# First lead chunk loaded and split in two column halves, with the head matmuls, hi/lo splits and their semaphore counts rearranged to match

A Trainium2 kernel in raw Bass, reviewed for correctness before it was run.

## The reference

~~~python
import numpy as np
import jax
import jax.numpy as jnp
def _softmax(x, axis=-1):
    return jax.nn.softmax(x, axis=axis)
def _gelu(x):
    return jax.nn.gelu(x, approximate=True)
def _silu(x):
    return jax.nn.silu(x)
def _sigmoid(x):
    return jax.nn.sigmoid(x)
def _layernorm(x, axis=-1, eps=1e-05):
    m = jnp.mean(x, axis=axis, keepdims=True)
    v = jnp.var(x, axis=axis, keepdims=True)
    return (x - m) / jnp.sqrt(v + eps)
def _scatter_add(tgt, idx, src, axis=0):
    return tgt.at[idx].add(src)
def _segment_sum(src, seg, n):
    return jax.ops.segment_sum(src, seg, n)
kernel_name = 'mk_adaln_ffn_d1_seqx_r4_e369a4'
def setup_inputs(seed: int=0):
    np.random.seed(seed)
    _w = jnp.asarray
    def _rec_inputs():
        import jax
        import jax.numpy as jnp
        _rk = jax.random.key(seed)
        x = -0.000125 + 0.9999 * jax.random.normal(jax.random.fold_in(_rk, 1), (4, 512, 512), jnp.float32)
        _lenS = 512 - jax.random.randint(jax.random.fold_in(_rk, 7), (4,), 0, max(1, 512 // 4) + 1, jnp.int32)
        _lenS2 = 512 - jax.random.randint(jax.random.fold_in(_rk, 8), (4,), 0, max(1, 512 // 4) + 1, jnp.int32)
        itok_B_0_3 = jax.random.randint(jax.random.fold_in(_rk, 11), (4,), 0, 4, jnp.int32)
        return (x, itok_B_0_3)
    x, itok_B_0_3 = _rec_inputs()
    def _L0_cond_setup():
        import jax, jax.numpy as jnp
        import numpy as np
        B, S, D_IN, D_OUT, R, E = (8, 512, 512, 512, 16, 4)
        key = jax.random.key(seed)
        ks = jax.random.split(key, 7)
        x = jax.random.normal(ks[0], (B, S, D_IN), dtype=jnp.float32)
        W_base = jax.random.normal(ks[1], (D_OUT, D_IN), dtype=jnp.float32) * 0.02
        Wt = jax.random.normal(ks[2], (D_IN, D_IN), dtype=jnp.float32) * 0.02
        A = jax.random.normal(ks[3], (E, R, D_IN), dtype=jnp.float32) * 0.02
        B_w = jax.random.normal(ks[4], (E, D_OUT, R), dtype=jnp.float32) * 0.02
        Wp = jax.random.normal(ks[5], (D_OUT, D_OUT), dtype=jnp.float32) * 0.02
        scaling = jnp.ones((E,), dtype=jnp.float32)
        adapter_idx = jax.random.randint(ks[6], (B,), 0, E)
        return {'x': x, 'W_base': W_base, 'Wt': Wt, 'A': A, 'B_w': B_w, 'Wp': Wp, 'scaling': scaling, 'adapter_idx': adapter_idx}
    _L0_cond_all = _L0_cond_setup()
    _L0_cond_in = {k: v for k, v in _L0_cond_all.items() if k in ('W_base', 'Wt', 'A', 'B_w', 'Wp', 'scaling')}
    del _L0_cond_all
    def _L0_ffn_setup():
        import jax, jax.numpy as jnp
        import numpy as np
        HIDDEN = 512
        INTER = 352
        NUM_EXPERTS = 16
        TOP_K = 2
        BATCH, SEQ = (2, 512)
        key = jax.random.key(seed)
        ks = jax.random.split(key, 5)
        scale_h = 1.0 / np.sqrt(HIDDEN)
        scale_i = 1.0 / np.sqrt(INTER)
        return {'hidden_states': jax.random.normal(ks[0], (BATCH, SEQ, HIDDEN), jnp.float32), 'gate_w': jax.random.normal(ks[1], (NUM_EXPERTS, HIDDEN), jnp.float32) * scale_h, 'w_gate': jax.random.normal(ks[2], (NUM_EXPERTS, INTER, HIDDEN), jnp.float32) * scale_h, 'w_up': jax.random.normal(ks[3], (NUM_EXPERTS, INTER, HIDDEN), jnp.float32) * scale_h, 'w_down': jax.random.normal(ks[4], (NUM_EXPERTS, HIDDEN, INTER), jnp.float32) * scale_i}
    _L0_ffn_all = _L0_ffn_setup()
    _L0_ffn_in = {k: v for k, v in _L0_ffn_all.items() if k in ('gate_w', 'w_gate', 'w_up', 'w_down')}
    del _L0_ffn_all
    return {'x': x, 'itok_B_0_3': itok_B_0_3, 'L0_cond_W_base': _L0_cond_in['W_base'], 'L0_cond_Wt': _L0_cond_in['Wt'], 'L0_cond_A': _L0_cond_in['A'], 'L0_cond_B_w': _L0_cond_in['B_w'], 'L0_cond_Wp': _L0_cond_in['Wp'], 'L0_cond_scaling': _L0_cond_in['scaling'], 'L0_ffn_gate_w': _L0_ffn_in['gate_w'], 'L0_ffn_w_gate': _L0_ffn_in['w_gate'], 'L0_ffn_w_up': _L0_ffn_in['w_up'], 'L0_ffn_w_down': _L0_ffn_in['w_down']}
def reference(x, itok_B_0_3, L0_cond_W_base, L0_cond_Wt, L0_cond_A, L0_cond_B_w, L0_cond_Wp, L0_cond_scaling, L0_ffn_gate_w, L0_ffn_w_gate, L0_ffn_w_up, L0_ffn_w_down):
    import jax
    import jax.numpy as jnp
    def _L0_cond_ref(x, W_base, Wt, A, B_w, Wp, scaling, adapter_idx):
        import jax, jax.numpy as jnp
        import numpy as np
        B, S, D_IN, D_OUT, R, E = (8, 512, 512, 512, 16, 4)
        base = jnp.einsum('bsi,oi->bso', x, W_base)
        h = jnp.einsum('bsi,ji->bsj', x, Wt)
        Ab = A[adapter_idx]
        Bb = B_w[adapter_idx]
        sc = scaling[adapter_idx]
        z = jnp.einsum('bsj,brj->bsr', h, Ab)
        l = jnp.einsum('bsr,bor->bso', z, Bb)
        lora_out = jnp.einsum('bso,po->bsp', l, Wp) * sc[:, None, None]
        return base + lora_out
    def _L0_ffn_ref(hidden_states, gate_w, w_gate, w_up, w_down):
        import jax, jax.numpy as jnp
        import numpy as np
        HIDDEN = 512
        INTER = 352
        NUM_EXPERTS = 16
        TOP_K = 2
        BATCH, SEQ = (2, 512)
        B, S, H = hidden_states.shape
        E = gate_w.shape[0]
        x = hidden_states.reshape(-1, H)
        T = x.shape[0]
        logits = jnp.dot(x.astype(jnp.float32), gate_w.astype(jnp.float32).T)
        probs = jax.nn.softmax(logits, axis=-1)
        topk_w, topk_idx = jax.lax.top_k(probs, TOP_K)
        topk_w = topk_w / (jnp.sum(topk_w, axis=-1, keepdims=True) + 1e-20)
        combine = jnp.zeros((T, E), dtype=x.dtype).at[jnp.arange(T)[:, None], topk_idx].add(topk_w.astype(x.dtype))
        g = jnp.einsum('th,eih->tei', x, w_gate)
        u = jnp.einsum('th,eih->tei', x, w_up)
        h = jax.nn.silu(g) * u
        expert_out = jnp.einsum('tei,ehi->teh', h, w_down)
        y = jnp.einsum('te,teh->th', combine, expert_out)
        return y.reshape(B, S, H)
    x = x + _L0_ffn_ref(_L0_cond_ref(x, L0_cond_W_base, L0_cond_Wt, L0_cond_A, L0_cond_B_w, L0_cond_Wp, L0_cond_scaling, itok_B_0_3), L0_ffn_gate_w, L0_ffn_w_gate, L0_ffn_w_up, L0_ffn_w_down)
    return x
_drawn_inputs = setup_inputs
def setup_inputs(seed=0):
    import zlib
    import numpy as np
    out = dict(_drawn_inputs(seed))
    spreads = {'L0_cond_scaling': (1.0, 0.6)}
    factors = {'L0_cond_Wt': 4.124, 'L0_cond_A': 4.3, 'L0_cond_B_w': 4.162, 'L0_cond_Wp': 4.211}
    for name, (base, spread) in spreads.items():
        noise = np.random.default_rng([zlib.crc32(name.encode()), seed]).standard_normal(out[name].shape)
        drawn = base * np.exp(spread * noise) if base else spread * noise
        out[name] = jnp.asarray(drawn.astype(out[name].dtype))
    for name, factor in factors.items():
        out[name] = (out[name] * factor).astype(out[name].dtype)
    return out
~~~

## The kernel before

This version passed the check below.

Parts that the change does not touch are left out, as marked.

~~~python
from contextlib import ExitStack, contextmanager, nullcontext
import concourse.bass as bass
from concourse import mybir
P = 128
F32 = mybir.dt.float32
F32R = mybir.dt.float32r
BF16 = mybir.dt.bfloat16
I32 = mybir.dt.int32
U32 = mybir.dt.uint32
ALU = mybir.AluOpType
ACT = mybir.ActivationFunctionType
AX_X = mybir.AxisListType.X
NBATCH, SEQ, H = 4, 512, 512
NADAPT, RANK = 4, 16
NEXP, INTER, TOPK = 16, 352, 2
NTOK = NBATCH * SEQ
KH = H // P
RR = NADAPT * RANK
CH = NTOK // P
CPB = CH // NBATCH
NSEL = CH * TOPK
KI = -(-INTER // P)
ILAST = INTER - (KI - 1) * P
NTILE = (NTOK * TOPK + NEXP * (P - 1)) // P
NFULL = NTOK * TOPK // P
TQ = 48
GU = 2 * INTER
GUW = KH * GU
DW = KI * H
EW = GUW + DW
PARTS = {"gu": (0, GUW), "dn": (GUW, DW)}
G2 = 2 * NEXP
Z2 = 2 * RANK
WG = Z2 + G2
WIDE = WG + 32
ZK = 3 * Z2
TABS = 5
NRAW, NSPLIT = 2, 3
HEAD = KH * RR + KH // 2 * H
WARM = 256
N_WARM0 = 16
C_WORDS, C_LOAD, C_AT_BY, C_SPLIT = 8, 7, 9, 10
AT_TURN, AT_RANKS, AT_TABLES, AT_NEED, AT_X = (4, 0), (6, 2), (12, 3), (13, 0), (CH - 1, 2)
NYST = 4
NXG, NYS = 8, 4
N_PE, NXS = 7, 4
N_LEAD, N_COPY, N_SOON = 9, 5, 4
T_RETIRE = (NFULL + 3, NFULL + 9)
Q = 32
N_FREE = 3
N_EARLY, C_FLOOR, N_AHEAD = 2, 12, 5
C_SECOND, N_LATE = CH - 1, 3
ROW_GU, ROW_DN = 2816, 2048
W_NEW, W_SLOT = NEXP, 2 * NEXP
SKIP = 4096
C_ID, C_IQ, C_TOK, C_ADP, C_AT, C_BEF, C_TOP, C_RNK, C_SEL, C_SCL, C_GT, C_IDS, CW = (
# ... lines 57 to 59 left out
def build(nc, cst, rcst, lead, head, head2, wt, wpt, wb, xin, x, wall, out):
    with ExitStack() as ctx:
        def sem(name):
            return ctx.enter_context(nc.semaphore(name))
# ... lines 64 to 77 left out
        SLOT = EW * 4
        o_hi, o_lo, o_raw = 0, NSPLIT * SLOT, 2 * NSPLIT * SLOT
        o_b = o_raw + NRAW * SLOT
        B_SIZE = 36864
        o_c = o_b + B_SIZE
        C_SIZE = arena_size - o_c
# ... lines 84 to 117 left out
        chosen, so_far = [r_t(n, [P, NEXP, CH], BF16) for n in ("chosen", "so_far")]
        t2 = r_t("t2", [P, CH, NEXP], F32)
        sums = r_t("sums", [P, CH], F32)
        cc = [r_t(f"cc{i}", [P, CH], F32) for i in range(8)]
        slot_f, place_f, tile_f = [r_t(n, [P, NSEL], F32) for n in ("slot_f", "place_f", "tile_f")]
        slot_i, part_i = [r_t(n, [P, NSEL], I32) for n in ("slot_i", "part_i")]
        wd = r_t("wd", [P, 4, NEXP], F32)
        wc = [r_t(f"wc{i}", [P, 1], F32) for i in range(4)]
        rr = r_t("rr", [P, 2], F32)
        words_f = r_t("words_f", [P, 2], F32)
        r_b = region(o_b, B_SIZE - WARM * 2)
        x_st1 = r_b("x_st1", [P, KH, SEQ], F32)
        wbt_v, x_st = lead_sb[:, :, 0], [lead_sb[:, :, 1], x_st1[:], x_st2[:], x_st3[:]]
        q_stack = r_b("q_stack", [P, NBATCH, H], F32R)
        z_stack = r_b("z_stack", [P, NBATCH, SEQ], F32R)
        q_st = r_b("q_st", [P, H], F32R)
        p_sb = r_b("p_sb", [P, H], F32)
        q_sb = r_b("q_sb", [P, KH, RR], F32)
        q_pick = r_b("q_pick", [P, NBATCH, P], F32R)
        pick = r_b("pick", [P, NBATCH, 2, RANK], F32)
        mask, scaled = [r_b(n, [P, NBATCH], F32) for n in ("mask", "scaled")]
        r_y = region(o_b, KH * H * 4)
        y_st = [r_y(f"y_st{i}", [P, H], F32) for i in range(NYST)]
        r_y = region(o_b, KH * H * 4)
        r_e = region(o_b + KH * H * 4, 2 * KH * H * 4)
# ... lines 143 to 169 left out
        T_WORD, T_REX, NTAB = range(3)
        T_TILES, T_RUNS, T_NEED = NEXP, NEXP + 1, NEXP + 2
        toks = r_c("toks", [P, N_EARLY], F32)
        need = r_c("need", [1, N_EARLY], F32)
        tabs = r_c("tabs", [1, NTAB, TQ], I32)
        warm = region(o_b + B_SIZE - WARM * 2, WARM * 2)("warm", [P, WARM], BF16)
        first_silu = r_c("first_silu", [P, 1], F32)
        ident = cs[:, C_ID:C_ID + P]
        bank = [ctx.enter_context(nc.psum_tensor(f"bank{i}", [P, 512], F32)) for i in range(8)]
        qs_bank = [bank[i] for i in (4, 6, 4, 6)]
        lg_bank = [bank[i] for i in (6, 7, 4, 5)]
        g_ps = bank[4][:].rearrange("p (k b n) -> p k b n", k=KH, n=NEXP)
        y_dram = nc.dram_tensor("y_rows", [NTOK, H], F32, kind="Internal").ap()
        d_cst, d_rc = sem("d_cst"), sem("d_rc")
        v_gt, v_qsum, v_xhi = sem("v_gt"), sem("v_qsum"), sem("v_xhi")
        d_lead = [sem(f"d_lead{k}") for k in range(KH)]
        d_wt, d_wpt, d_wb = [[sem(f"d_{n}{i}") for i in range(2)] for n in ("wt", "wpt", "wb")]
        d_x = [[sem(f"d_x{b}_{i}") for i in range(2)] for b in range(NBATCH)]
        d_out = [sem(f"d_out{b}") for b in range(NBATCH)]
        d_y = [sem(f"d_y{i}") for i in range(NYST)]
        m_p, m_qt, m_q, m_qg, m_g, m_lt, m_lg, m_rk, m_tb = [
            sem("m_" + n) for n in ("p", "qt", "q", "qg", "g", "lt", "lg", "rk", "tb")]
        m_qs = sem("m_qs")
        m_y = sem("m_y")
        a_p, a_q, a_ghi, a_lt, a_exp = [sem("a_" + n) for n in ("p", "q", "ghi", "lt", "exp")]
        a_xhi, v_xlo = sem("a_xhi"), sem("v_xlo")
        a_whi, v_wlo = sem("a_whi"), sem("v_wlo")
        a_z, v_z, a_qs = sem("a_z"), sem("v_z"), sem("a_qs")
        a_y = sem("a_y")
# ... lines 199 to 208 left out
        v_chain = sem("v_chain")
        d_w = {part: sem(f"d_{part}") for part in PARTS}
        d_xs = [sem(f"d_xs{i}") for i in range(NXS)]
        v_xr = sem("v_xr")
        d_g = [sem(f"d_g{i}") for i in range(NXG)]
        d_s = [sem(f"d_s{i}") for i in range(NYS)]
        p_turn = sem("p_turn")
        a_gu, a_dn, v_gu, v_dn = sem("a_gu"), sem("a_dn"), sem("v_gu"), sem("v_dn")
        m_xt, m_ga, m_gu, m_ht, m_dn = [sem("m_" + n) for n in ("xt", "ga", "gu", "ht", "dn")]
        a_xt, v_xt, a_sg, v_h, a_ht, v_ht, a_ys = [
            sem(n) for n in ("a_xt", "v_xt", "a_sg", "v_h", "a_ht", "v_ht", "a_ys")]
        def x_halves(b, i):
            return KH * (b > 0) + 2 * max(b - 1, 0) + i
        X_ALL = x_halves(NBATCH, 0)
        blk = ctx.enter_context(nc.Block())
        @contextmanager
        def in_use(eng, count, t):
            if t < surely.get(eng.engine, NFULL):
                yield
            else:
                with eng.If(count > t):
                    yield
        surely = {}
        def gate_first(t):
            return t == 3 or t >= NFULL
        def go_on(eng, rest, count, t):
            if t >= NFULL:
                rest.enter_context(eng.If(count > t))
                surely[eng.engine] = t + 1
        def table(eng, row, at, least, most):
            cell = at if isinstance(at, bass.DynSlice) else slice(at, at + 1)
            return nc.values_load(tabs[0:1, row, cell], engines=[eng.engine], min_val=least, max_val=most,
                                  skip_runtime_bounds_check_because="made on the chip, from counts that the shapes bound")
        def tile_count(eng):
            eng.wait_ge(v_tab, 1)
            return table(eng, T_REX, T_TILES, NFULL, NTILE)
        def tile_word(eng, t):
            word = table(eng, T_WORD, t, 0, W_SLOT * NSPLIT - 1)
            run = eng.snap(word & (NEXP - 1))
            return run, eng.snap((word // W_NEW) & 1), eng.snap(((run + 1) & 1) * EW), eng.snap((word // W_SLOT) * EW)
        def x_rows(t):
            return bank[0][:] if t < N_PE else xt[t % 2][:]
        def load_part(e, part, ex, at):
            off, n = PARTS[part]
            e.dma_start(w_raw[:, bass.ds(at + off, n)], wall[bass.ds(ex, 1), :, off:off + n].rearrange("a p n -> p (a n)"),
                        max_dma_last_dim=ROW_GU if part == "gu" else ROW_DN).then_inc(d_w[part], 16)
        def split_weights(e, count, t, word, part, own, first=0):
            gu = part == "gu"
            off, n = PARTS[part]
            act = own is a_gu or own is a_dn
            if t == 0:
                if act:
                    e.wait_ge(d_w[part], 16)
                    e.wait_ge(v_xlo, X_ALL)
                else:
                    e.wait_ge(a_gu if gu else a_dn, 1)
                    e.wait_ge(m_g, 1)
                split_part(e, act, (NRAW - 1) * EW + off + first, off + first, n - first, own)
                return
            run, new, src, dst = word
            fresh = new > 0 if t < surely.get(e.engine, NFULL) else new * W_SLOT * 2 + count > W_SLOT * 2 + t
            with e.If(fresh):
                if act:
                    e.wait_ge(d_w[part], (run + 1) * 16)
                    if t < NSPLIT:
                        e.wait_ge(m_tb, 2)
                    else:
                        e.wait_ge(m_gu if gu else m_dn, t - 2)
                else:
                    e.wait_ge(a_gu if gu else a_dn, run + 1)
                split_part(e, act, src + off, dst + off, n, own)
        def split_part(e, act, src, dst, n, own):
            raw, hi = w_raw[:, bass.ds(src, n)], w_hi[:, bass.ds(dst, n)]
            if act:
                e.activation(hi, raw, ACT.Copy).then_inc(own, 1)
            else:
                e.tensor_tensor(w_lo[:, bass.ds(dst, n)], raw, hi, ALU.subtract).then_inc(own, 1)
        @blk.sync
        def _(e):
            def load(dst, src, s):
                e.dma_start(dst, src).then_inc(s, 16)
            halves = [slice(i * KH // 2, (i + 1) * KH // 2) for i in range(2)]
            def load_x(b):
                for i, half in enumerate(halves):
                    load(x_st[b][:, half], xin[b][:, half], d_x[b][i])
            for k in range(KH):
                load(lead_sb[:, k], lead[:, k], d_lead[k])
            load(head2_sb[:], head2, d_wpt[0])
            load(wpt_sb[:], wpt, d_wpt[1])
            load(cs[:], cst, d_cst)
            load(head_sb[:], head, d_wt[0])
            load(wb_sb[:, halves[0]], wb[:, halves[0]], d_wb[0])
            load(wt_sb[:], wt, d_wt[1])
            load(wb_sb[:, halves[1]], wb[:, halves[1]], d_wb[1])
            load_x(1)
            load_x(2)
            e.wait_ge(m_p, 2)
            load_x(3)
            load(rc[:], rcst, d_rc)
            for c in range(CH):
                if c < NBATCH:
                    rows = slice(c * SEQ, (c + 1) * SEQ)
                    e.dma_start(out[rows, :], x[rows, :]).then_inc(d_out[c], 16)
                if c == NBATCH:
                    rows = slice(C_FLOOR * P, NTOK)
                    e.dma_start(y_dram[rows, :], x[rows, :]).then_inc(d_fill, 16)
                if c == C_FLOOR:
                    e.wait_ge(d_fill, 16)
                e.wait_ge(a_y, c + 1)
                e.dma_start(y_dram[c * P:(c + 1) * P, :], y_st[c % NYST][:]).then_inc(d_y[c % NYST], 16)
                if c == C_SECOND:
                    e.wait_ge(v_w12, 1)
                    for part in PARTS:
                        e.wait_ge(d_w[part], 16)
                        load_part(e, part, table(e, T_REX, 1, 0, NEXP - 1), 0)
                if c == C_LOAD:
# ... lines 325 to 329 left out
            def later_weights(t):
                run, new, at, _ = tile_word(e, t)
                with e.If(new * SKIP + runs - run > SKIP + NRAW):
                    ex = table(e, T_REX, bass.ds(run + NRAW, 1), 0, NEXP - 1)
                    for part in PARTS:
                        e.wait_ge(v_gu if part == "gu" else v_dn, run + 1)
                        e.sem_inc(p_turn, 1)
                        e.wait_ge(d_w[part], (run + NRAW) * 16)
                        e.sem_inc(p_turn, 1)
                        load_part(e, part, ex, at)
# ... lines 340 to 362 left out
        def _(e):
            def k_sum(dst, pairs, first=True, last=True):
                for i, (a, b) in enumerate(pairs):
                    mm = e.matmul(dst, a, b, start=first and i == 0, stop=last and i == len(pairs) - 1)
                return mm
            def low_rank(dst, a, top, big, landed, k, first, last):
                e.wait_ge(landed[k // (KH // 2)], 16)
                rows = top[:, KH * RR + k * H:KH * RR + (k + 1) * H] if k < KH // 2 else big[:, k - KH // 2]
                return k_sum(dst, [(a[:, k], rows)], first=first, last=last)
            def b_pair(k):
                for half in range(2):
# ... lines 374 to 377 left out
                mm = low_rank(bank[5][0:RR, :], at_s, head_sb, wt_sb, d_wt, k, k == 0, k == KH - 1)
                if k == KH - 1:
                    mm.then_inc(m_p, 1)
                e.wait_ge(d_wb[k // (KH // 2)], 16)
                mm = k_sum(bank[5][RR:P, :], [(gt_s[:, k], wb_sb[:, k])], first=k == 0, last=k == KH - 1)
                if k == KH - 1:
                    mm.then_inc(m_p, 1)
            def keep_warm(n):
                for _ in range(n):
                    e.matmul(bank[7][:, 0:WARM], warm[:, 0:P], warm[:], start=True, stop=True)
            e.wait_ge(p_warm, 1)
            keep_warm(N_WARM0)
            def y_first(k, chunks):
                def add(c, x, w):
                    e.matmul(bank[c][:], x[:, 0, k, c * P:(c + 1) * P], w[:, k],
                             start=k == 0 and x is x_hi and w is w_base_hi, stop=False, skip_group_check=True)
                e.wait_ge(a_whi, k + 1)
                if k == 0:
                    e.wait_ge(v_xhi, 1)
                else:
                    e.wait_ge(a_xhi, k)
                for c in chunks:
                    add(c, x_hi, w_base_hi)
                e.wait_ge(v_wlo, k + 1)
                for c in chunks:
                    add(c, x_hi, w_base_lo)
                e.wait_ge(v_xlo, k + 1)
                for c in chunks:
                    add(c, x_lo, w_base_hi)
            def q_turn():
                e.wait_ge(d_cst, 16)
                e.wait_ge(v_qsum, 1)
                for k in range(KH):
                    mm = e.transpose(bank[7][:, k * RR:(k + 1) * RR], q_sum[:, k * P:(k + 1) * P], ident[0:RR, 0:RR])
                mm.then_inc(m_q, 1)
            def gate_b():
                e.wait_ge(v_q, 1)
                k_sum(bank[7][0:RR, KH * RR:KH * RR + NEXP], [(q_sb[:, k], gt_s[:, k, 0]) for k in range(KH)]).then_inc(m_qg, 1)
            def pick_rows(b):
# ... lines 417 to 419 left out
                if b >= 2:
                    e.wait_ge(a_qs, b - 1)
                e.matmul(qs_bank[b][:], q_pick[:, b], q_st[:], start=True, stop=True).then_inc(m_qs, 1)
            def gate_matrix():
                e.wait_ge(a_p, 1)
# ... lines 425 to 427 left out
                for h in range(KH):
                    mm = e.matmul(bank[4][:, h * P:(h + 1) * P], p_sb[:, h * P:(h + 1) * P],
                                  pick[:].rearrange("p b a n -> p (b a n)"), start=True, stop=True)
                mm.then_inc(m_g, 1)
            def logits(b):
                if b == 0:
                    e.wait_ge(v_glo, 1)
                    e.wait_ge(a_qs, NBATCH)
                if b == NBATCH - 1:
                    e.wait_ge(v_gpad, 2)
                g = [g_sb[:, k].rearrange("p b h n -> p (b h n)")[:, b * WG:b * WG + WIDE] for k in range(KH)]
                for i in range(2):
                    e.wait_ge(v_xlo, x_halves(b, i + 1) if b else KH)
                    mm = k_sum(lg_bank[b][0:WIDE, :], [(g[k], x[:, b, k]) for k in (2 * i, 2 * i + 1) for x in (x_hi, x_lo)],
                               first=i == 0, last=i == 1)
                mm.then_inc(m_lt, 1)
            def logits_turn():
                e.wait_ge(a_lt, NBATCH)
                e.wait_ge(a_z, 1)
                e.wait_ge(v_z, 1)
                for r in range(CPB):
                    mm = e.transpose(bank[6][:, r * P:(r + 1) * P], lt_sb[:, r * P:(r + 1) * P], ident)
                mm.then_inc(m_lg, 1)
            def y_base(c, ks):
                b, r = divmod(c, CPB)
                e.wait_ge(a_y, c - 3)
                for k in ks:
                    hi, lo = (v[:, b, k, r * P:(r + 1) * P] for v in (x_hi, x_lo))
                    e.wait_ge(v_xlo, x_halves(b, k // 2 + 1))
                    e.matmul(bank[c % 4][:], hi, w_base_hi[:, k], start=k == 0, stop=False, skip_group_check=True)
                    e.matmul(bank[c % 4][:], hi, w_base_lo[:, k], start=False, stop=False, skip_group_check=True)
                    e.matmul(bank[c % 4][:], lo, w_base_hi[:, k], start=False, stop=False, skip_group_check=True)
            def y_rank(c):
                b, r = divmod(c, CPB)
                e.wait_ge(a_qs, NBATCH)
                e.wait_ge(a_z, 2 * (b + 1))
                e.wait_ge(v_z, b + 1)
                e.matmul(bank[c % 4][:], z_stack[0:ZK, b, r * P:(r + 1) * P], q_stack[0:ZK, b],
                         start=False, stop=True, skip_group_check=True).then_inc(m_y, 1)
            def ranks():
                e.wait_ge(v_cho, 1)
                e.matmul(bank[6][:, 0:CH * NEXP], tri[:], chosen[:].rearrange("p n c -> p (n c)"), start=True, stop=False)
                e.wait_ge(v_per, 1)
                e.matmul(bank[6][:, 0:CH * NEXP], ones[:], so_far[:].rearrange("p n c -> p (n c)"), start=False, stop=True)
                e.matmul(bank[6][:, CH * NEXP:(CH + 1) * NEXP], ones[:], so_far[:, :, CH - 1], start=True, stop=True).then_inc(m_rk, 1)
            def words_turn():
                e.wait_ge(v_wd, 1)
# ... lines 475 to 487 left out
                mm.then_inc(m_tb, 1)
            def x_turn(e, count, t):
                with in_use(e, count, t):
                    e.wait_ge(d_g[t % NXG], 16 * (t // NXG + 1))
                    if t == 0:
                        e.wait_ge(a_y, CH - NYST + 1)
                    if t >= 1:
                        e.wait_ge(v_xt, t)
                    for k in range(KH):
                        rows = xg[t % NXG][:].rearrange("p (r k) -> p k r", k=KH)[:, k]
                        mm = e.transpose(bank[0][:, k * P:(k + 1) * P], rows, ident)
                    mm.then_inc(m_xt, 1)
            y_first(0, range(NYST))
            y_first(1, range(NYST))
            y_first(2, (0, 1))
            b_pair(0)
            b_pair(1)
            y_first(2, (2, 3))
            q_turn()
            e.wait_ge(v_gt, 1)
            a_gate_pair(0)
            a_gate_pair(1)
            pick_rows(0)
            pick_rows(1)
            gate_b()
# ... lines 513 to 515 left out
            a_gate_pair(3)
            y_first(3, (0,))
            gate_matrix()
            y_first(3, (1, 2, 3))
            for b in range(NBATCH):
                logits(b)
            for c in range(NYST):
                y_rank(c)
            for c in range(NYST, CH):
                for k in range(KH):
                    if (c, k) == AT_TURN:
# ... lines 527 to 621 left out
                        h_turn(t - 1)
                    if t + 1 < N_PE:
                        x_turn(e, count, t + 1)
                    if t < NTILE:
                        gate_up(t)
                    if t + 1 < NTILE:
                        words[t + 1] = tile_word(e, t + 1)
                    if t >= 2:
                        down(t - 1)
        @blk.scalar
        def _(e):
            halves = [slice(i * KH // 2, (i + 1) * KH // 2) for i in range(2)]
            for k in range(KH):
                e.wait_ge(d_lead[k], 16)
                e.activation(w_base_hi[:, k], wbt_v[:, k], ACT.Copy).then_inc(a_whi, 1)
                if k > 0:
                    e.activation(x_hi[:, 0, k], x_st[0][:, k], ACT.Copy).then_inc(a_xhi, 1)
            e.wait_ge(m_qt, 2)
            e.activation(q_sum[:], bank[6][RR:P, :], ACT.Copy).then_inc(a_q, 1)
            e.wait_ge(d_cst, 16)
            e.wait_ge(v_qsum, 1)
            e.activation(q_st[0:RR], q_sum[:], ACT.Copy, scale=cs[0:RR, C_SCL:C_SCL + 1]).then_inc(a_q, 1)
            def x_split(b, i):
                e.wait_ge(d_x[b][i], 16)
                e.activation(x_hi[:, b, halves[i]], x_st[b][:, halves[i]], ACT.Copy).then_inc(a_xhi, 1)
            def q_out(b):
                e.wait_ge(m_qs, b + 1)
                e.activation(q_stack[0:ZK, b], qs_bank[b][0:ZK], ACT.Copy).then_inc(a_qs, 1)
            def logits_out(b):
                e.wait_ge(m_lt, b + 1)
                e.activation(lt_sb[b * G2:(b + 1) * G2], lg_bank[b][Z2:WG], ACT.Copy).then_inc(a_lt, 1)
            def z_out(b):
                e.activation(z_stack[0:Z2, b], lg_bank[b][0:Z2], ACT.Copy).then_inc(a_z, 1)
                e.wait_ge(a_z, 2 * b + 1)
                e.activation(z_stack[2 * Z2:ZK, b], z_stack[0:Z2, b], ACT.Copy).then_inc(a_z, 1)
            def y_stage(c):
                e.wait_ge(m_y, c + 1)
                if c >= NYST:
                    e.wait_ge(d_y[c % NYST], 16 * (c // NYST))
                e.activation(y_st[c % NYST][:], bank[c % 4][:], ACT.Copy).then_inc(a_y, 1)
            def x_evac(t):
                with in_use(e, count, t):
# ... lines 664 to 667 left out
                    if t >= 2:
                        e.wait_ge(m_gu, t - 1)
                    e.activation(xt_hi[t % 2][:], x_rows(t), ACT.Copy).then_inc(a_xt, 1)
            for b in range(3):
                q_out(b)
            x_split(1, 0)
            q_out(3)
            e.wait_ge(m_p, 2)
            e.activation(p_sb[:], bank[5][:], ACT.Copy).then_inc(a_p, 1)
            x_split(1, 1)
            e.wait_ge(m_g, 1)
            e.activation(g_sb[:, :, 0:2 * NBATCH, 0], g_ps, ACT.Copy).then_inc(a_ghi, 1)
            for b in (2, 3):
                for i in range(2):
# ... lines 682 to 696 left out
            for c in range(4, CH):
                y_stage(c)
                if c == C_AT_BY:
                    e.wait_ge(v_where, 1)
                    e.activation(oh_q[:, :, 1], oh_q[:, :, 4], ACT.Copy, scale=cs[:, C_AT:C_AT + 1]).then_inc(a_at, 1)
                if c == C_SPLIT:
                    count = tile_count(e)
# ... lines 704 to 709 left out
            def h_evac(t):
                with in_use(e, count, t):
                    e.wait_ge(m_ht, t + 1)
                    if t >= 2:
                        e.wait_ge(m_dn, t - 1)
                    e.activation(ht_hi[t % 2][:], bank[1][:, 0:KI * P], ACT.Copy).then_inc(a_ht, 1)
            def silu(t):
                with in_use(e, count, t):
# ... lines 718 to 721 left out
                    for i in range(NYST - 1) if t == 0 else ():
                        e.wait_ge(d_y[i], 16 * (CH // NYST))
                    if t >= 2:
                        e.wait_ge(v_h, t - 1)
                    e.activation(sg[t % 2][:], bank[2 + t % 2][:, 0:INTER], ACT.Silu).then_inc(a_sg, 1)
            def y_weighted(t):
                with in_use(e, count, t):
# ... lines 729 to 731 left out
                    if t >= NYS:
                        e.wait_ge(d_s[t % NYS], 16 * (t // NYS))
                    e.activation(ys[t % NYS][:], bank[6 + t % 2][:], ACT.Copy, scale=wtab[:, t:t + 1]).then_inc(a_ys, 1)
            split_weights(e, count, 1, ahead, "gu", a_gu)
            x_evac(1)
# ... lines 737 to 773 left out
        @blk.vector
        def _(e):
            done = [0]
            def step(ins):
                done[0] += 1
                ins.then_inc(v_chain, 1)
                e.wait_ge(v_chain, done[0])
            def over_e(v):
                return v.unsqueeze(2).to_broadcast([P, CH, NEXP])
            def over_c(v):
                return v.unsqueeze(1).to_broadcast([P, CH, NEXP])
            halves = [slice(i * KH // 2, (i + 1) * KH // 2) for i in range(2)]
            for k in range(KH):
                if k == 0:
                    e.wait_ge(d_lead[0], 16)
                    e.tensor_copy(x_hi[:, 0, 0], x_st[0][:, 0]).then_inc(v_xhi, 1)
                e.wait_ge(a_whi, k + 1)
                e.tensor_tensor(w_base_lo[:, k], wbt_v[:, k], w_base_hi[:, k], ALU.subtract).then_inc(v_wlo, 1)
                if k == 0:
                    e.wait_ge(v_xhi, 1)
                else:
                    e.wait_ge(a_xhi, k)
                e.tensor_tensor(x_lo[:, 0, k], x_st[0][:, k], x_hi[:, 0, k], ALU.subtract).then_inc(v_xlo, 1)
            e.wait_ge(d_cst, 16)
            gt_in = cs[:, C_GT:C_GT + KH * NEXP].rearrange("p (k n) -> p k n", n=NEXP)
            e.tensor_copy(gt_s[:], gt_in.unsqueeze(2).to_broadcast([P, KH, NBATCH, NEXP])).then_inc(v_gt, 1)
            step(e.tensor_copy(mask[:], cs[:, C_IDS:C_IDS + NBATCH].bitcast(I32)))
            step(e.tensor_scalar(mask[:], mask[:], cs[:, C_ADP:C_ADP + 1], None, ALU.is_equal))
            e.tensor_scalar(scaled[:], mask[:], cs[:, C_SCL:C_SCL + 1], None, ALU.mult).then_inc(v_mask, 1)
            e.memset(pick[RR:P, :, 0], 0.0).then_inc(v_pick, 1)
            e.tensor_copy(pick[RR:P, :, 1], cs[RR:P, C_ID + RR:C_ID + P].rearrange("p (b n) -> p b n", n=NEXP)).then_inc(v_pick, 1)
            e.tensor_tensor(pick[0:RR, :, 0], mask[0:RR].unsqueeze(2).to_broadcast([RR, NBATCH, RANK]),
                            cs[0:RR, C_RNK:C_RNK + RANK].unsqueeze(1).to_broadcast([RR, NBATCH, RANK]),
                            ALU.mult).then_inc(v_pick, 1)
            for b in range(NBATCH):
                e.tensor_scalar(q_pick[:, b], cs[:, C_SEL:C_SEL + P], mask[:, b:b + 1], None, ALU.mult).then_inc(v_qpick, 1)
            def x_low(b, i):
                half = halves[i]
                e.wait_ge(a_xhi, x_halves(b, i))
                e.tensor_tensor(x_lo[:, b, half], x_st[b][:, half], x_hi[:, b, half], ALU.subtract).then_inc(v_xlo, 1)
            def z_low(b):
                lg = lg_bank[b]
                e.wait_ge(a_z, 2 * b + 1)
                e.tensor_tensor(z_stack[Z2:2 * Z2, b], lg[0:Z2], z_stack[0:Z2, b], ALU.subtract).then_inc(v_z, 1)
            e.wait_ge(a_q, 1)
            e.tensor_tensor(q_sum[:], bank[6][0:RR, :], q_sum[:], ALU.add).then_inc(v_qsum, 1)
            e.wait_ge(m_q, 1)
            e.tensor_copy(q_sb[:].rearrange("p k r -> p (k r)"), bank[7][:, 0:KH * RR]).then_inc(v_q, 1)
            e.wait_ge(v_qsum, 1)
            e.wait_ge(a_q, 2)
            e.scalar_tensor_tensor(q_st[RR:P], q_sum[:], cs[0:RR, C_SCL:C_SCL + 1], q_st[0:RR], ALU.mult, ALU.subtract).then_inc(v_qlo, 1)
            e.wait_ge(m_qg, 1)
            e.wait_ge(v_mask, 1)
# ... lines 827 to 829 left out
            e.wait_ge(a_ghi, 1)
            e.tensor_tensor(g_sb[:, :, 0:2 * NBATCH, 1], g_ps, g_sb[:, :, 0:2 * NBATCH, 0], ALU.subtract).then_inc(v_glo, 1)
            e.tensor_copy(g_sb[:, :, 2 * NBATCH, 0], g_ps[:, :, 0]).then_inc(v_gpad, 1)
            e.tensor_copy(g_sb[:, :, 2 * NBATCH, 1], g_ps[:, :, 0]).then_inc(v_gpad, 1)
# ... lines 834 to 852 left out
            step(e.tensor_reduce(mx[:], lg, AX_X, ALU.max))
            e.tensor_tensor(sh[:], lg, over_e(mx[:]), ALU.subtract).then_inc(v_sh, 1)
            e.wait_ge(v_sh, 1)
            step(e.scalar_tensor_tensor(t1[:], sh[:], 0.0, rev, ALU.is_ge, ALU.mult))
# ... lines 857 to 956 left out
            iqs = cs[:, C_IQ:C_IQ + TQ].unsqueeze(1).to_broadcast([P, NSEL, TQ])
            e.wait_ge(m_y, 2 * CPB)
            e.tensor_tensor(where, wide(tile_f[:]), iqs, ALU.is_equal).then_inc(v_where, 1)
            e.wait_ge(v_where, 1)
# ... lines 961 to 977 left out
            step(e.tensor_reduce(need[:], bank[7][0:1, 0:N_EARLY * P].rearrange("p (i n) -> p i n", n=P), AX_X, ALU.max))
            e.tensor_scalar(tabs[:, T_REX, T_NEED:T_NEED + N_EARLY], need[:], float(C_FLOOR * P - 1), None, ALU.max).then_inc(v_need, 1)
            softmax_second()
            token_weights()
# ... lines 982 to 988 left out
            e.wait_ge(m_g, 1)
            e.tensor_tensor(w_lo[:, 0:half], w_raw[:, raw_0:raw_0 + half], w_hi[:, 0:half], ALU.subtract).then_inc(v_chain, 1)
            done[0] += 1
            e.wait_ge(v_chain, done[0])
# ... lines 993 to 996 left out
            def y_low(t):
                with in_use(e, count, t):
                    e.wait_ge(a_xt, t + 1)
                    e.tensor_tensor(xt_lo[t % 2][:], x_rows(t), xt_hi[t % 2][:], ALU.subtract).then_inc(v_xt, 1)
            def x_turned(t):
                n = t - N_PE
# ... lines 1003 to 1008 left out
            def h_low(t):
                with in_use(e, count, t):
                    e.wait_ge(a_ht, t + 1)
                    e.tensor_tensor(ht_lo[t % 2][:], bank[1][:, 0:KI * P], ht_hi[t % 2][:], ALU.subtract).then_inc(v_ht, 1)
            def product(t):
                with in_use(e, count, t):
# ... lines 1015 to 1068 left out
        def _(e):
# ... lines 1070 to 1084 left out
            def scatter(t):
                with in_use(e, count, t):
# ... lines 1087 to 1097 left out
                    e.indirect_dma_start(out=out, out_offset=bass.IndirectOffsetOnAxis(ap=sidx[:, t:t + 1], axis=0),
                                         in_=ys[t % NYS][:], in_offset=None, bounds_check=NTOK - 1,
                                         oob_is_err=False, compute_op=ALU.add).then_inc(d_s[t % NYS], 16)
            e.wait_ge(v_need, 1)
            for t in range(N_EARLY):
# ... lines 1103 to 1108 left out
            for i in range(NYST):
                e.wait_ge(d_y[i], 16 * (CH // NYST))
            gather(2)
            e.wait_ge(m_ht, 1)
# ... lines 1113 to 1126 left out
def kernel(**inputs):
# ... lines 1128 to 1130 left out
    get = {k: np.asarray(v) for k, v in inputs.items()}
    def chunks(a):
        return a.reshape(KH, P, -1).transpose(1, 0, 2)
    cst = np.zeros((P, CW), np.float32)
# ... lines 1135 to 1142 left out
    cst[:, C_RNK:C_RNK + RANK] = rank[:, None] == np.arange(RANK)
    cst[:, C_SEL:C_SEL + ZK] = (rank[:, None] == np.arange(ZK) % RANK) & (low[:, None] == np.arange(ZK) // (2 * Z2))
    rcst = np.zeros((P, RW), np.float32)
    rcst[:, R_TRI:R_TRI + P] = np.triu(np.ones((P, P)), 1) - 1
    rcst[:, R_ONE:R_ONE + P] = 1
    rcst[:, R_REV:R_REV + NEXP] = NEXP - np.arange(NEXP)
    rcst[:, R_THR:R_THR + 16] = P * np.arange(16)
    rcst[:, R_CUM:R_CUM + 256] = np.tril(np.ones((NEXP, NEXP))).reshape(-1)
    rcst[:, R_IM:R_IM + P] = np.arange(P)
    rcst[:, R_TH3:R_TH3 + 5] = NSPLIT * np.arange(1, 6)
    x = get["x"]
    xin = x.reshape(NBATCH, SEQ, KH, P).transpose(0, 3, 2, 1)
    at = chunks(get["L0_cond_A"].reshape(RR, H).T)
    bw = chunks(get["L0_cond_B_w"].transpose(1, 0, 2).reshape(H, RR))
    gt = chunks(get["L0_ffn_gate_w"].T)
    cst[:, C_IDS:C_IDS + NBATCH] = get["itok_B_0_3"][None, :].view(np.float32)
    cst[:, C_SCL] = np.tile(np.repeat(get["L0_cond_scaling"], RANK), P // RR)
    cst[:, C_GT:C_GT + KH * NEXP] = gt.reshape(P, -1)
    wt, wpt = chunks(get["L0_cond_Wt"]), chunks(get["L0_cond_Wp"].T)
    head, head2 = [np.concatenate([a.reshape(P, -1), w[:, :KH // 2].reshape(P, -1)], axis=1) for a, w in ((at, wt), (bw, wpt))]
    gu = [get[n].transpose(0, 2, 1).reshape(NEXP, P, KH, INTER) for n in ("L0_ffn_w_gate", "L0_ffn_w_up")]
    gu = np.concatenate([g.transpose(0, 2, 1, 3) for g in gu], axis=3)
    gu = gu.transpose(0, 2, 1, 3).reshape(NEXP, P, GUW)
    dn = np.zeros((NEXP, KI * P, H), np.float32)
    dn[:, :INTER] = get["L0_ffn_w_down"].transpose(0, 2, 1)
    dn = dn.reshape(NEXP, KI, P, H).transpose(0, 2, 1, 3).reshape(NEXP, P, DW)
    arrays = {
        "cst": cst, "rcst": rcst, "head": head, "head2": head2,
        "wt": wt[:, KH // 2:], "wpt": wpt[:, KH // 2:],
        "wb": chunks(get["L0_cond_W_base"]),
        "lead": np.stack([chunks(get["L0_cond_W_base"].T), xin[0]], axis=2),
        "xin": xin, "x": x.reshape(NTOK, H), "wall": np.concatenate([gu, dn], axis=2),
    }
    arrays = {k: np.ascontiguousarray(v) for k, v in arrays.items()}
    nc = bacc.Bacc("TRN2", target_bir_lowering=False, num_devices=1)
    aps = {k: nc.dram_tensor(k, v.shape, mybir.dt.from_np(v.dtype), kind="ExternalInput").ap() for k, v in arrays.items()}
    out = nc.dram_tensor("out", (NTOK, H), F32, kind="ExternalOutput").ap()
    build(nc, out=out, **aps)
    r = run_bass_kernel_spmd(nc, [arrays], core_ids=[0])
    return r.results[0]["out"].reshape(NBATCH, SEQ, H)
~~~

## The change

The kernel's first matmuls wait for one 512 KiB transfer holding chunk 0 of the base weight and of batch 0's x. The change packs that chunk on the host as two halves, each with 256 weight columns and 256 x columns, and gives each half its own DMA and semaphores. TensorE can then start on output chunks 0 and 1 with half the data, through `y_piece`. Chunks k = 1 to 3 keep the old path with counts that start one lower, and `N_WARM0` drops because the wait is shorter.

~~~diff
--- before.py
+++ after.py
@@ -37,9 +37,10 @@
 TABS = 5
 NRAW, NSPLIT = 2, 3
 HEAD = KH * RR + KH // 2 * H
 WARM = 256
-N_WARM0 = 16
+N_WARM0 = 14
+HH = H // 2
 C_WORDS, C_LOAD, C_AT_BY, C_SPLIT = 8, 7, 9, 10
 AT_TURN, AT_RANKS, AT_TABLES, AT_NEED, AT_X = (4, 0), (6, 2), (12, 3), (13, 0), (CH - 1, 2)
 NYST = 4
 NXG, NYS = 8, 4
@@ -126,8 +127,9 @@
         rr = r_t("rr", [P, 2], F32)
         words_f = r_t("words_f", [P, 2], F32)
         r_b = region(o_b, B_SIZE - WARM * 2)
         x_st1 = r_b("x_st1", [P, KH, SEQ], F32)
+        first_sb = lead_sb[:, 0].rearrange("p a n -> p (a n)").rearrange("p (i a n) -> p i a n", i=2, a=2)
         wbt_v, x_st = lead_sb[:, :, 0], [lead_sb[:, :, 1], x_st1[:], x_st2[:], x_st3[:]]
         q_stack = r_b("q_stack", [P, NBATCH, H], F32R)
         z_stack = r_b("z_stack", [P, NBATCH, SEQ], F32R)
         q_st = r_b("q_st", [P, H], F32R)
@@ -180,10 +182,12 @@
         lg_bank = [bank[i] for i in (6, 7, 4, 5)]
         g_ps = bank[4][:].rearrange("p (k b n) -> p k b n", k=KH, n=NEXP)
         y_dram = nc.dram_tensor("y_rows", [NTOK, H], F32, kind="Internal").ap()
         d_cst, d_rc = sem("d_cst"), sem("d_rc")
-        v_gt, v_qsum, v_xhi = sem("v_gt"), sem("v_qsum"), sem("v_xhi")
+        v_gt, v_qsum = sem("v_gt"), sem("v_qsum")
         d_lead = [sem(f"d_lead{k}") for k in range(KH)]
+        d_first = [sem(f"d_first{i}") for i in range(2)]
+        a_fwhi, v_fxhi, v_fwlo, v_fxlo = sem("a_fwhi"), sem("v_fxhi"), sem("v_fwlo"), sem("v_fxlo")
         d_wt, d_wpt, d_wb = [[sem(f"d_{n}{i}") for i in range(2)] for n in ("wt", "wpt", "wb")]
         d_x = [[sem(f"d_x{b}_{i}") for i in range(2)] for b in range(NBATCH)]
         d_out = [sem(f"d_out{b}") for b in range(NBATCH)]
         d_y = [sem(f"d_y{i}") for i in range(NYST)]
@@ -217,9 +221,9 @@
         m_xt, m_ga, m_gu, m_ht, m_dn = [sem("m_" + n) for n in ("xt", "ga", "gu", "ht", "dn")]
         a_xt, v_xt, a_sg, v_h, a_ht, v_ht, a_ys = [
             sem(n) for n in ("a_xt", "v_xt", "a_sg", "v_h", "a_ht", "v_ht", "a_ys")]
         def x_halves(b, i):
-            return KH * (b > 0) + 2 * max(b - 1, 0) + i
+            return (KH - 1) * (b > 0) + 2 * max(b - 1, 0) + i
         X_ALL = x_halves(NBATCH, 0)
         blk = ctx.enter_context(nc.Block())
         @contextmanager
         def in_use(eng, count, t):
@@ -290,9 +294,11 @@
             halves = [slice(i * KH // 2, (i + 1) * KH // 2) for i in range(2)]
             def load_x(b):
                 for i, half in enumerate(halves):
                     load(x_st[b][:, half], xin[b][:, half], d_x[b][i])
-            for k in range(KH):
+            for i in range(2):
+                load(first_sb[:, i], lead[:, 0].rearrange("p a n -> p (a n)").rearrange("p (i a n) -> p i a n", i=2, a=2)[:, i], d_first[i])
+            for k in range(1, KH):
                 load(lead_sb[:, k], lead[:, k], d_lead[k])
             load(head2_sb[:], head2, d_wpt[0])
             load(wpt_sb[:], wpt, d_wpt[1])
             load(cs[:], cst, d_cst)
@@ -386,23 +392,34 @@
                 for _ in range(n):
                     e.matmul(bank[7][:, 0:WARM], warm[:, 0:P], warm[:], start=True, stop=True)
             e.wait_ge(p_warm, 1)
             keep_warm(N_WARM0)
+            def y_piece(i):
+                cols = slice(i * HH, (i + 1) * HH)
+                jobs = [(c, cols) for c in range(CPB // 2)] + ([(c, slice(0, H)) for c in range(CPB // 2, CPB)] if i else [])
+                def add(x, w):
+                    for c, n in jobs:
+                        e.matmul(bank[c][:, n], x[:, 0, 0, c * P:(c + 1) * P], w[:, 0, n],
+                                 start=x is x_hi and w is w_base_hi and (i == 0 or c >= CPB // 2), stop=False, skip_group_check=True)
+                e.wait_ge(a_fwhi, i + 1)
+                e.wait_ge(v_fxhi, i + 1)
+                add(x_hi, w_base_hi)
+                e.wait_ge(v_fwlo, i + 1)
+                add(x_hi, w_base_lo)
+                e.wait_ge(v_fxlo, i + 1)
+                add(x_lo, w_base_hi)
             def y_first(k, chunks):
                 def add(c, x, w):
                     e.matmul(bank[c][:], x[:, 0, k, c * P:(c + 1) * P], w[:, k],
-                             start=k == 0 and x is x_hi and w is w_base_hi, stop=False, skip_group_check=True)
-                e.wait_ge(a_whi, k + 1)
-                if k == 0:
-                    e.wait_ge(v_xhi, 1)
-                else:
-                    e.wait_ge(a_xhi, k)
+                             start=False, stop=False, skip_group_check=True)
+                e.wait_ge(a_whi, k)
+                e.wait_ge(a_xhi, k)
                 for c in chunks:
                     add(c, x_hi, w_base_hi)
-                e.wait_ge(v_wlo, k + 1)
+                e.wait_ge(v_wlo, k)
                 for c in chunks:
                     add(c, x_hi, w_base_lo)
-                e.wait_ge(v_xlo, k + 1)
+                e.wait_ge(v_xlo, k)
                 for c in chunks:
                     add(c, x_lo, w_base_hi)
             def q_turn():
                 e.wait_ge(d_cst, 16)
@@ -436,9 +453,9 @@
                 if b == NBATCH - 1:
                     e.wait_ge(v_gpad, 2)
                 g = [g_sb[:, k].rearrange("p b h n -> p (b h n)")[:, b * WG:b * WG + WIDE] for k in range(KH)]
                 for i in range(2):
-                    e.wait_ge(v_xlo, x_halves(b, i + 1) if b else KH)
+                    e.wait_ge(v_xlo, x_halves(b, i + 1) if b else KH - 1)
                     mm = k_sum(lg_bank[b][0:WIDE, :], [(g[k], x[:, b, k]) for k in (2 * i, 2 * i + 1) for x in (x_hi, x_lo)],
                                first=i == 0, last=i == 1)
                 mm.then_inc(m_lt, 1)
             def logits_turn():
@@ -496,9 +513,10 @@
                     for k in range(KH):
                         rows = xg[t % NXG][:].rearrange("p (r k) -> p k r", k=KH)[:, k]
                         mm = e.transpose(bank[0][:, k * P:(k + 1) * P], rows, ident)
                     mm.then_inc(m_xt, 1)
-            y_first(0, range(NYST))
+            y_piece(0)
+            y_piece(1)
             y_first(1, range(NYST))
             y_first(2, (0, 1))
             b_pair(0)
             b_pair(1)
@@ -630,13 +648,15 @@
                         down(t - 1)
         @blk.scalar
         def _(e):
             halves = [slice(i * KH // 2, (i + 1) * KH // 2) for i in range(2)]
-            for k in range(KH):
+            for i in range(2):
+                e.wait_ge(d_first[i], 16)
+                e.activation(w_base_hi[:, 0, i * HH:(i + 1) * HH], first_sb[:, i, 0], ACT.Copy).then_inc(a_fwhi, 1)
+            for k in range(1, KH):
                 e.wait_ge(d_lead[k], 16)
                 e.activation(w_base_hi[:, k], wbt_v[:, k], ACT.Copy).then_inc(a_whi, 1)
-                if k > 0:
-                    e.activation(x_hi[:, 0, k], x_st[0][:, k], ACT.Copy).then_inc(a_xhi, 1)
+                e.activation(x_hi[:, 0, k], x_st[0][:, k], ACT.Copy).then_inc(a_xhi, 1)
             e.wait_ge(m_qt, 2)
             e.activation(q_sum[:], bank[6][RR:P, :], ACT.Copy).then_inc(a_q, 1)
             e.wait_ge(d_cst, 16)
             e.wait_ge(v_qsum, 1)
@@ -782,18 +802,20 @@
                 return v.unsqueeze(2).to_broadcast([P, CH, NEXP])
             def over_c(v):
                 return v.unsqueeze(1).to_broadcast([P, CH, NEXP])
             halves = [slice(i * KH // 2, (i + 1) * KH // 2) for i in range(2)]
-            for k in range(KH):
-                if k == 0:
-                    e.wait_ge(d_lead[0], 16)
-                    e.tensor_copy(x_hi[:, 0, 0], x_st[0][:, 0]).then_inc(v_xhi, 1)
-                e.wait_ge(a_whi, k + 1)
+            for i in range(2):
+                part = slice(i * HH, (i + 1) * HH)
+                e.wait_ge(d_first[i], 16)
+                e.tensor_copy(x_hi[:, 0, 0, part], first_sb[:, i, 1]).then_inc(v_fxhi, 1)
+                e.wait_ge(a_fwhi, i + 1)
+                e.tensor_tensor(w_base_lo[:, 0, part], first_sb[:, i, 0], w_base_hi[:, 0, part], ALU.subtract).then_inc(v_fwlo, 1)
+                e.wait_ge(v_fxhi, i + 1)
+                e.tensor_tensor(x_lo[:, 0, 0, part], first_sb[:, i, 1], x_hi[:, 0, 0, part], ALU.subtract).then_inc(v_fxlo, 1)
+            for k in range(1, KH):
+                e.wait_ge(a_whi, k)
                 e.tensor_tensor(w_base_lo[:, k], wbt_v[:, k], w_base_hi[:, k], ALU.subtract).then_inc(v_wlo, 1)
-                if k == 0:
-                    e.wait_ge(v_xhi, 1)
-                else:
-                    e.wait_ge(a_xhi, k)
+                e.wait_ge(a_xhi, k)
                 e.tensor_tensor(x_lo[:, 0, k], x_st[0][:, k], x_hi[:, 0, k], ALU.subtract).then_inc(v_xlo, 1)
             e.wait_ge(d_cst, 16)
             gt_in = cs[:, C_GT:C_GT + KH * NEXP].rearrange("p (k n) -> p k n", n=NEXP)
             e.tensor_copy(gt_s[:], gt_in.unsqueeze(2).to_broadcast([P, KH, NBATCH, NEXP])).then_inc(v_gt, 1)
@@ -1165,13 +1187,15 @@
     gu = gu.transpose(0, 2, 1, 3).reshape(NEXP, P, GUW)
     dn = np.zeros((NEXP, KI * P, H), np.float32)
     dn[:, :INTER] = get["L0_ffn_w_down"].transpose(0, 2, 1)
     dn = dn.reshape(NEXP, KI, P, H).transpose(0, 2, 1, 3).reshape(NEXP, P, DW)
+    lead = np.stack([chunks(get["L0_cond_W_base"].T), xin[0]], axis=2)
+    lead[:, 0] = lead[:, 0].reshape(P, 2, 2, HH).transpose(0, 2, 1, 3).reshape(P, 2, H)
     arrays = {
         "cst": cst, "rcst": rcst, "head": head, "head2": head2,
         "wt": wt[:, KH // 2:], "wpt": wpt[:, KH // 2:],
         "wb": chunks(get["L0_cond_W_base"]),
-        "lead": np.stack([chunks(get["L0_cond_W_base"].T), xin[0]], axis=2),
+        "lead": lead,
         "xin": xin, "x": x.reshape(NTOK, H), "wall": np.concatenate([gu, dn], axis=2),
     }
     arrays = {k: np.ascontiguousarray(v) for k, v in arrays.items()}
     nc = bacc.Bacc("TRN2", target_bir_lowering=False, num_devices=1)
~~~

## The check

The check is the build for the chip, then a run in the instruction-level simulator with its race detector on. The run must end, and the outputs must be finite and agree with the reference within bounds. The ways it can end:

A. it passes
B. a data race: two accesses to the same memory (SBUF, PSUM or DRAM) that nothing orders, a PSUM bank conflict among them
C. a semaphore race: a wait that different increments can meet, or an increment or clear that is not ordered with a wait and can change what the wait sees
D. deadlock or hang: instructions wait on each other for ever, whether the build finds the cycle, the simulator stops, or the run times out
E. NaN or inf turns up in an output or on the way
F. wrong values: finite, but they differ from the reference by more than the check allows
G. a read of memory that was never written or still holds another tile's data, or an access out of bounds
H. the build refuses the kernel: no space, an operand or instruction that the hardware rules do not allow, or a check of the builder such as low-precision accumulation
I. the chip stops the program with an error

## The review, before the run

**Shared count helper (least trusted).** `x_halves` changes from `KH * (b > 0)` to `(KH - 1) * (b > 0)`. It is used against two semaphores whose batch-0 contributions differed before the change, so both need recounting.

`v_xlo`: before, VectorE incremented it for k = 0..3, which is 4. Now k = 0 goes to `v_fxlo`, leaving 3. After `x_low(b, i)` the count is 3 + 2(b-1) + i + 1, which equals the new `x_halves(b, i + 1)`. The waits in `logits` and `y_base` and the wait on `X_ALL` (now 9) agree with that.

`a_xhi`: before, ScalarE incremented it only under `if k > 0`, which is 3. Now it is `range(1, KH)`, still 3, so this semaphore did not move. `x_split(1, 0)` brings it to 4, (1,1) to 5, (2,0) to 6, (2,1) to 7, (3,0) to 8 and (3,1) to 9.

The consumer `x_low` is untouched: `e.wait_ge(a_xhi, x_halves(b, i))`. With the old helper it waited for 4, 5, 6, 7, 8, 9, exactly right. With the new helper it waits for 3, 4, 5, 6, 7, 8, so every call is satisfied one split too early. It needed `x_halves(b, i + 1)`.

`x_low` then reads `x_hi[:, b, half]`, written by that ScalarE activation. It also reads `x_st[b][:, half]`, written by a DMA whose only visible wait is `d_x[b][i]` inside `x_split`. Both orderings are lost. PE's reads of `x_hi` in `logits` for batches 2 and 3 relied on the same chain through `v_xlo`.

Could something else order them? `e.wait_ge(a_ghi, 1)` on VectorE follows both batch 1 splits in ScalarE's order, so it may cover batch 1 if those calls come after it. Batches 2 and 3 are split after the `g_sb` copy, so `a_ghi` does not cover them. `x_low(2, 0)` needs count 6 and waits for 5, which batch 1 already supplies. `x_low(3, 1)` needs 9 and waits for 8. An elided `z_low` wait might order one pair by accident, but hardly all of them. Batch 3 is loaded late, after `e.wait_ge(m_p, 2)`, so there VectorE may even read before the data lands.

**Checked and found safe.**
- Host packing: the chunk goes from (a, i, n) to (i, a, n). `first_sb` uses `"p (i a n) -> p i a n"` on both sides of the DMA, so `first_sb[:, i, 0]` is weight half i and `first_sb[:, i, 1]` is x half i.
- The visible uses of `wbt_v` and `x_st[0]` now start at k = 1, so no visible code reads chunk 0 in its old layout.
- `y_piece(0)`: banks 0 and 1, columns 0..255, x columns 0..255, all in half 0. Waits on `a_fwhi`, `v_fxhi`, `v_fwlo` and `v_fxlo` are for 1, each met by one increment.
- `y_piece(1)`: banks 0 and 1 take columns 256..511 with start false. The Trainium skill's PSUM page says a starting matmul clears the bits of the whole 2 KiB bank, so the first write there overwrites and later ones add. Banks 2 and 3 start over the full width after both halves are ready.
- `y_first(k)`, k = 1..3: `a_whi`, `a_xhi`, `v_wlo` and `v_xlo` each reach k after chunk k.
- `logits(0)` waits `v_xlo >= 3`. Chunk 0's `x_lo` was written earlier on VectorE and PE already waited for `v_fxlo >= 2`.
- VectorE's own reads of `x_hi` in the first loop are guarded by `v_fxhi`.
- Every visible use of the removed `v_xhi` is gone, and the net five extra semaphores fit easily.
- Numerics: the same three products per output; only the tiling of chunk 0 differs.

An early wait cannot hang. Values may come out right when ScalarE runs ahead, but the race detector should report the unordered read. An unwritten read or wrong values are the secondary outcomes.

A 0.03, B 0.84, C 0.02, D 0.02, E 0.02, F 0.03, G 0.03, H 0.01, I 0.00

Forecast: B.

## The result

The version failed with a data race.

~~~text
RaceCondition: Single-core race (core 0)
READ(x_st1_103) without proper synchronization with prior op WRITE(x_st1_103) that updates d_x1_0 to 16, but this READ only waited on d_x1_0 >= 0. The prior op is SDMA packets on HWDGE queue of SP (qSPDynamicHW) engines 0,1,2,3,4,5,6,7,8,9,10,11,12,13,14,15 (#12 on engine 0).
Prior Instruction I-186 :  SP DMACopy out=[dt.float32@x_st1_103_set:[[2048, 128], [1, 1024]]] in=[dt.float32@xin_set+262144:[[2048, 128], [1, 1024]]] queue=qSPDynamicHW mode=Copy oob_is_err=True cce_op=AluOpType.bypass single_packet=False ant_dge_precooked=True  update:S[d_x1_0]+=16
Current Instruction I-15384 : DVE TensorTensor wait:S[a_xhi]>=3 out=[dt.float32r@x_lo_63_set+2048:[[8192, 128], [1, 1024]]] in=[dt.float32@x_st1_103_set:[[2048, 128], [1, 1024]], dt.float32r@x_hi_53_set+2048:[[8192, 128], [1, 1024]]] op=AluOpType.subtract  update:S[v_xlo]++1
~~~

## The repair

A later version passed the same check. Against the failing version:

~~~diff
--- before.py
+++ after.py
@@ -825,19 +825,19 @@
             e.memset(pick[RR:P, :, 0], 0.0).then_inc(v_pick, 1)
             e.tensor_copy(pick[RR:P, :, 1], cs[RR:P, C_ID + RR:C_ID + P].rearrange("p (b n) -> p b n", n=NEXP)).then_inc(v_pick, 1)
             e.tensor_tensor(pick[0:RR, :, 0], mask[0:RR].unsqueeze(2).to_broadcast([RR, NBATCH, RANK]),
                             cs[0:RR, C_RNK:C_RNK + RANK].unsqueeze(1).to_broadcast([RR, NBATCH, RANK]),
                             ALU.mult).then_inc(v_pick, 1)
             for b in range(NBATCH):
                 e.tensor_scalar(q_pick[:, b], cs[:, C_SEL:C_SEL + P], mask[:, b:b + 1], None, ALU.mult).then_inc(v_qpick, 1)
             def x_low(b, i):
                 half = halves[i]
-                e.wait_ge(a_xhi, x_halves(b, i))
+                e.wait_ge(a_xhi, x_halves(b, i + 1))
                 e.tensor_tensor(x_lo[:, b, half], x_st[b][:, half], x_hi[:, b, half], ALU.subtract).then_inc(v_xlo, 1)
             def z_low(b):
                 lg = lg_bank[b]
                 e.wait_ge(a_z, 2 * b + 1)
                 e.tensor_tensor(z_stack[Z2:2 * Z2, b], lg[0:Z2], z_stack[0:Z2, b], ALU.subtract).then_inc(v_z, 1)
             e.wait_ge(a_q, 1)
             e.tensor_tensor(q_sum[:], bank[6][0:RR, :], q_sum[:], ALU.add).then_inc(v_qsum, 1)
             e.wait_ge(m_q, 1)
             e.tensor_copy(q_sb[:].rearrange("p k r -> p (k r)"), bank[7][:, 0:KH * RR]).then_inc(v_q, 1)
~~~

## Why

**The fault.** One helper served two semaphores, and the change moved only one of them. The edit to `x_halves` replaced `KH * (b > 0)` with `(KH - 1) * (b > 0)`.

- `v_xlo` did move. Chunk 0's low part now increments `v_fxlo`, so batch 0 gives `v_xlo` 3 instead of 4.
- `a_xhi` did not move. Before, ScalarE incremented it only under `if k > 0`; now the loop is `range(1, KH)`. Both give 3 for batch 0.

The consumer kept the line `e.wait_ge(a_xhi, x_halves(b, i))`. Under the old formula this was 4 for `x_low(1, 0)`: three batch-0 increments plus that of `x_split(1, 0)`. The old base of 4 against a semaphore that held only 3 supplied the missing one. With base 3, `x_halves(1, 0)` is 3.

**How the message arises.** The flagged DVE instruction has `wait:S[a_xhi]>=3`. Its output offset 2048 and run of 1024 place it at batch 1, first half, which is `x_low(1, 0)`.

1. ScalarE's three increments for k = 1, 2, 3 of batch 0 already bring `a_xhi` to 3.
2. The increment that matters is the fourth. It comes from the activation in `x_split(1, 0)`, which stands behind `e.wait_ge(d_x[b][i], 16)`.
3. VectorE does not wait for that fourth increment, so it inherits nothing about `d_x1_0`. The tool states this as "this READ only waited on d_x1_0 >= 0".
4. The other access is the SP DMA that fills the first half of `x_st1`. Nothing orders it before the subtraction's read.

The same subtraction also reads `x_hi[:, 1, half]`, which `x_split(1, 0)` writes, so by the counts that read is unordered too. The message names only `x_st1`. The remaining calls wait for 4 to 8 where 5 to 9 are needed. Consumers that learn about `x_hi` only through `v_xlo`, as `logits` appears to for batches 2 and 3, lose the same link. For batch 1 `logits` has another: it waits for `v_glo`, which follows `a_ghi`, and ScalarE makes that increment after both batch 1 splits.

**The repair.** It is one line: `e.wait_ge(a_xhi, x_halves(b, i + 1))`. The waits become 4, 5, 6, 7, 8, 9, which are the values of `a_xhi` after each split. Each wait now depends on the split that writes the half being read, and through that split on the half's DMA. This is a cure, because the missing dependency is restored.

The new `x_halves` stays as it was in the failing version, and rightly so: `logits`, `y_base` and `X_ALL` need its base of 3 for `v_xlo`. Both semaphores now follow the same numbering. The split DMAs, `y_piece`, the host packing and `N_WARM0` are untouched by the repair and had nothing to do with the failure.

**Not settled.** Only the first race is reported. Whether the later `x_low` calls would each have been flagged, and whether the values would have been wrong, is not run.

## On a chip

A run on a chip could go wrong as well: the code does not order VectorE's subtraction after the DMA into `x_st1` or after the `x_hi` write, so `x_lo` could be formed from stale bytes with no error. This rests on the code and on the Trainium skill's DMA page, by which only the full increment of 16 shows that data has landed. How often the timing would expose it is not shown.

## The review in hindsight

The forecast was right, in letter and in cause. The deciding step was to recount each semaphore separately after the helper changed: `v_xlo` drops to 3 for batch 0, while `a_xhi` "did not move". The review then listed the waits 3 to 8 against the needed 4 to 9 and named `x_halves(b, i + 1)`, which is the repair.

Its hedge was looser than the result. It allowed that `e.wait_ge(a_ghi, 1)` might cover batch 1 and placed the sure risk in batches 2 and 3, yet the tool flagged the first half of batch 1. That hedge was stated as conditional on where the calls stand, and the `x_low` calls are in lines left out, so it could not be closed by reading.

## What to carry to other kernels

When a helper turns an index into a semaphore count, list every semaphore waited on through it and recount the increments of each after the change. Two semaphores that looked aligned may have differed by one, with one call site quietly relying on the difference. A threshold one below the count it needs does not make that wait hang; it can let the reader go before the producer it needs, and the wait no longer carries what that producer had waited for, such as a DMA.
